# A change to a kernel

A Trainium2 kernel in raw Bass. Each change is traced through the code before it is run; then its result is given, and at the end why.

## The inputs

From the reference program:

~~~python
kernel_name = 'mk_gnn_ffn_d1_gnn_r8_0b0455'
~~~

The reference program's inputs, by name, type and shape:

~~~text
x: float32 [1250, 768]
src: int32 [20000]
dst: int32 [20000]
L0_gnn_W_fc: float32 [64, 64]
L0_gnn_attn_l: float32 [12, 64]
L0_gnn_attn_r: float32 [12, 64]
L0_gnn_W_res: float32 [64, 64]
L0_ffn_gate_w: float32 [32, 768]
L0_ffn_W1: float32 [32, 768, 256]
L0_ffn_b1: float32 [32, 256]
L0_ffn_W2: float32 [32, 256, 256]
L0_ffn_b2: float32 [32, 256]
L0_ffn_W3: float32 [32, 256, 256]
L0_ffn_b3: float32 [32, 256]
L0_ffn_Wl: float32 [32, 256, 768]
L0_ffn_bl: float32 [32, 768]
~~~

## The kernel

This version passes the check below. Parts that the changes do not touch are left out, as marked.

~~~python
from contextlib import ExitStack
import concourse.bass as bass
from concourse import mybir
ALU = mybir.AluOpType
ACT = mybir.ActivationFunctionType
AX = mybir.AxisListType
F32 = mybir.dt.float32
BF16 = mybir.dt.bfloat16
F16 = mybir.dt.float16
I32 = mybir.dt.int32
U32 = mybir.dt.uint32
RMAX = bass.bass_isa.ReduceOp.max
P = 128
SLOPE = 0.2
LN_EPS = 1e-5
WSLOTS = 4
BIAS1 = 4
BT = 4
SLOTS = 16
APB = 10
MAX_RANGE = 60.0
FAR = 8192.0
GROUPS = (0, 43, 60, 74, 86, 96, 105, 113, 121, 129, 136, 142, 149, 155, 157)
class Chain:
    def __init__(self, eng, sem):
        self.eng, self.sem, self.n = eng, sem, 0
    def link(self, ins):
        ins.then_inc(self.sem, 1)
        self.n = self.n + 1
        self.eng.wait_ge(self.sem, self.n)
def at_col(a, i):
    return a[:, i:i + 1] if isinstance(i, int) else a[:, bass.ds(i, 1)]
def at_mid(a, i):
    return a[:, i] if isinstance(i, int) else a[:, bass.ds(i, 1)].squeeze(1)
def run(eng, n, body, chain=None, links=0, first=False):
    n0 = chain.n if chain else 0
    if first:
        body(0, False)
    with eng.Fori(int(first), n - 1) as q:
        if chain:
            chain.n = n0 + q * links
        body(q, False)
    if chain:
        chain.n = n0 + (n - 1) * links
    body(n - 1, True)
def gnn_moe_kernel(nc, x, src, dst, W_fc, attn_l, attn_r, W_res, gate_w,
                   W1, b1, W2, b2, W3, b3, Wl, bl, out, h2_dram, y_dram, res_dram):
    N, F = x.shape
    H, D = attn_l.shape
    E = src.shape[0]
    NX, _, HID = W1.shape
    NT = -(-N // P)
    NP = NT * P
    LAST = N - (NT - 1) * P
    C6 = F // P
    HC = HID // P
    ET = E // P
    EREM = E - ET * P
    NE = ET + 1
    ETP = 160
    ET1 = ETP - P
    D1 = D + 1
    DX = D + 2
    FX = H * DX
    HH = H // 2
    OT = 2 * N // P
    NG = len(GROUPS) - 1
    NB = -(-NE // BT)
    RB = SLOTS // BT
    assert NT == 10 and F == 768 and H == 12 and D == 64 and NX == 32 and HID == 256
    assert GROUPS[-1] == NE and EREM == 32 and NP - N <= P
    h_dram = nc.dram_tensor("edge_rows", (NP, FX), F32, kind="Internal").ap()
    dm_dram = nc.dram_tensor("dst_cols", (NE * P,), BF16, kind="Internal").ap()
    with ExitStack() as ctx:
        def sb(name, shape, dt=F32):
            return ctx.enter_context(nc.sbuf_tensor(name, shape, dt))
        def sem(name):
            return ctx.enter_context(nc.semaphore(name))
        banks = [ctx.enter_context(nc.psum_tensor(f"bank{i}", [P, 512], F32)) for i in range(6)]
        duo = ctx.enter_context(nc.psum_tensor("duo", [P, 2, 512], F32))
# ... lines 81 to 100 left out
        base = xs[:, :].rearrange("p (t f) -> p t f", t=NT)
        hT = hres[:, :].rearrange("p (t c n) -> p t c n", t=NT, c=C6)
        G = ring[:, :].rearrange("p (s h e) -> p s h e", s=SLOTS, h=H)
# ... lines 104 to 112 left out
        gate_n = carve(ring, o, [F], parts=NX)
        bn = carve(ring, o + F, [3, HID], parts=NX)
        o += 2 * F
        bdn = carve(ring, o, [2, P])
        at = carve(ring, o + 2 * P, [C6, 2, 2])
# ... lines 118 to 131 left out
        def bias_bank(t, i):
            return banks[(1 + 2 * (t % 3) + i) % 6][:, 0:F // 2]
# ... lines 134 to 144 left out
        YR = 4
# ... lines 146 to 171 left out
        ident = sb("ident", [P, P])
        ones_f = sb("ones_f", [P, P])
        ones_b = sb("ones_b", [P, P], BF16)
        before = sb("before", [P, P], BF16)
        zeros = sb("zeros", [P, 1])
        iota_p = sb("iota_p", [P, P], F16)
        iota_c = sb("iota_c", [P, 1])
# ... lines 179 to 184 left out
        sd_t = sb("sd_t", [P, 2, ETP])
# ... lines 186 to 189 left out
        fd = sb("fd", [P, ETP])
        dd = sb("dd", [P, ETP])
        first = sb("first", [P, NG])
# ... lines 193 to 205 left out
        red = sb("red", [P, 4])
# ... lines 207 to 241 left out
        (const_ready, const2_ready, pool_chain, dve_chain, edges_zeroed, edges_in, gnnw_zeroed, gnnw_in,
# ... lines 243 to 250 left out
         slots_done, slots_ready, bias_done, base_ready, xg_zeroed, xg_turned, xgT_a, xgT_d,
         l1_done, g1_ready, l2_done, g2_ready, l3_done, z_ready, l4a_done, l4_done, ya_ready,
         yd_ready, gathers_begun, scatters_begun, rank_max_ready, rank_all_ready, flag3_ready,
         extra_step, ex_in_w, ex_in_x, ex_out, sum_ready, out_done) = [sem(n) for n in (
             "const_ready const2_ready pool_chain dve_chain edges_zeroed edges_in gnnw_zeroed gnnw_in "
             "small_in edges_float dmr_ready dm_out edges_turned first_spread first_taken si_ready ndm_ready "
             "bd_turned bd_ready bda_done bda_ready var1_ready sd1_ready h_ready h_turned hT_ready "
             "ft_done ft_ready h_out oht_ready red_ready red_turned top_ready top_spread flag2_ready "
# ... lines 259 to 263 left out
             "slots_done slots_ready bias_done base_ready xg_zeroed xg_turned xgT_a xgT_d "
             "l1_done g1_ready l2_done g2_ready l3_done z_ready l4a_done l4_done ya_ready "
             "yd_ready gathers_begun scatters_begun rank_max_ready rank_all_ready flag3_ready "
             "extra_step ex_in_w ex_in_x ex_out sum_ready out_done").split()]
        x_in = [sem(f"x_in{i}") for i in range(NT)]
        oht_in = [sem(f"oht_in{i}") for i in range(4)]
        g_in = [sem(f"g_in{i}") for i in range(RB)]
        h2_out = [sem(f"h2_out{i}") for i in range(2)]
        w_in = [sem(f"w_in{i}") for i in range(WSLOTS)]
# ... lines 273 to 276 left out
        WE = 3 * NE
        WT = WE + 5 + WH * H
        WEND = W0 + NT * WT
        XS = 58
        X0, XK = XS + 4 * 2 * NT + 5, 20
        OC = [(0, 40), (40, 80), (80, 120), (120, NE)]
        AB = [(a, min(NE, a + APB)) for a in range(0, NE, APB)]
        def group_of(j):
            return [g for g in range(NG) if GROUPS[g] <= j < GROUPS[g + 1]][0]
        def batch(b):
            return range(BT * b, min(NE, BT * b + BT))
        def batch_slots(b):
            k = BT * b % SLOTS
            return slice(k, k + len(batch(b)))
        def gathered(b):
            return sum(16 * len(batch(i)) for i in range(b % RB, b + 1, RB))
        def pair(g, i):
            return banks[2 + 2 * (g % 2) + i][:, 0:HH * D1].rearrange("p (h e) -> p h e", e=D1)
        block = ctx.enter_context(nc.Block())
        def rows(t):
            return LAST if t == NT - 1 else P
        def chunks(a, c):
            n = a.shape[-1] // P
            return a.rearrange("p (q c) -> p c q", c=n)[:, c, :]
        @block.sync
        def _(sp):
            sp.wait_ge(edges_zeroed, 2)
            for k, a in enumerate((src, dst)):
                sp.dma_start(edges[:, k, :], a[0:P * P].rearrange("(t e) -> t e", e=P)).then_inc(edges_in, 16)
                sp.dma_start(edges[0:ET - P, 2 + k, :],
                             a[P * P:ET * P].rearrange("(t e) -> t e", e=P)).then_inc(edges_in, 16)
                sp.dma_start(edges[ET - P:ET - P + 1, 2 + k, 0:EREM],
                             a[ET * P:E].rearrange("(t e) -> t e", t=1)).then_inc(edges_in, 16)
            for t in range(NT):
                sp.dma_start(base[0:rows(t), t, :], x[t * P:t * P + rows(t), :]).then_inc(x_in[t], 16)
            sp.dma_start(base[LAST:P, NT - 1, :], x[0:P - LAST, :]).then_inc(x_in[NT - 1], 16)
            sp.wait_ge(dmr_ready, 1)
            sp.dma_start(dm_dram[0:P * P].rearrange("(t e) -> t e", e=P), dmr[:, 0, :]).then_inc(dm_out, 16)
# ... lines 315 to 324 left out
            def load_expert(e, s):
                for tile, w in ((w1s, W1), (w2s, W2), (w3s, W3), (wls, Wl)):
                    w_e = w[e] if isinstance(e, int) else w[bass.ds(e, 1), :, :].squeeze(0)
                    sp.dma_start(tile[s].rearrange("p c m -> p (c m)"),
                                 w_e.rearrange("(p c) m -> p (c m)", p=P)).then_inc(w_in[s], 16)
# ... lines 330 to 345 left out
            with sp.If(sp.value_load(flags[0:1, 2:3]) > 0):
                with sp.Fori(0, OT) as j:
                    sp.wait_ge(extra_step, j * XK + (X0 + 1))
                    e = sp.snap(sp.value_load(at_col(ov_exi[0:1, :], j)), min_val=0, max_val=NX - 1)
                    for tile, w in ((w1s, W1), (w2s, W2), (w3s, W3), (wls, Wl)):
                        sp.dma_start(tile[0].rearrange("p c m -> p (c m)"),
                                     w[bass.ds(e, 1), :, :].squeeze(0)
                                     .rearrange("(p c) m -> p (c m)", p=P)).then_inc(ex_in_w, 16)
                sp.wait_ge(extra_step, X0 + OT * XK + 1)
            for i in range(2):
                sp.wait_ge(y_out[i], 16 * (NX // 2))
            for t in range(NT + YR - 1):
                if t < NT:
                    if t >= YR:
                        sp.wait_ge(sum_ready, t - YR + 1)
                    sp.dma_start(ypair[t % YR][0:rows(t), :],
                                 y_dram[2 * t * P:2 * (t * P + rows(t)), :]
                                 .rearrange("(p k) f -> p (k f)", k=2)).then_inc(ypair_in[t % YR], 16)
                u = t - (YR - 1)
                if u >= 0:
                    sp.wait_ge(sum_ready, u + 1)
                    sp.dma_start(out[u * P:u * P + rows(u), :], base[0:rows(u), u, :]).then_inc(out_done, 16)
            sp.wait_ge(out_done, 16 * NT)
        @block.gpsimd
        def _(pool):
            g = nc.gpsimd
            ch = Chain(pool, pool_chain)
            g.memset(edges[:, 2, :], 0).then_inc(edges_zeroed, 1)
            g.memset(edges[:, 3, :], N - 1).then_inc(edges_zeroed, 1)
            g.memset(bdn[:, :, :], 0.0).then_inc(gnnw_zeroed, 1)
            g.memset(at[:, :, :, :], 0.0).then_inc(gnnw_zeroed, 1)
            ch.link(g.memset(ident[:, :], 0.0))
            ch.link(g.affine_select(out=ident[:, :], in_=ident[:, :], compare_op=ALU.not_equal, fill=1.0,
                                    base=0, pattern=[[-1, P]], channel_multiplier=1))
            ch.link(g.memset(ones_f[:, :], 1.0))
            ch.link(g.iota(iota_p[:, :], pattern=[[1, P]], base=0, channel_multiplier=0,
                           allow_small_or_imprecise_dtypes=True))
            ch.link(g.iota(iota_c[:, :], pattern=[[0, 1]], base=0, channel_multiplier=1,
                           allow_small_or_imprecise_dtypes=True))
            ch.link(g.memset(zeros[:, :], 0.0))
# ... lines 386 to 394 left out
            ch.link(g.iota(pair_id[:, :], pattern=[[2 * P, NT], [1, 2]], base=1, channel_multiplier=2,
                           allow_small_or_imprecise_dtypes=True))
            ch.link(g.affine_select(out=valid[:, :], in_=ones_f[:, 0:1], compare_op=ALU.is_ge, fill=0.0,
                                    base=LAST - 1, pattern=[[0, 1]], channel_multiplier=-1))
            pool.sem_inc(const2_ready, 1)
            token_bound = pool.to_reg(NP - 1)
            row_bound = pool.to_reg(2 * NP - 1)
            pool.wait_ge(flag2_ready, 1)
            with pool.If(pool.value_load(flags[0:1, 1:2]) < 1):
# ... lines 404 to 430 left out
            def gather(e, b):
                ch.link(g.tensor_copy(gi[b][:, :], at_col(slot_g, e)))
                pool.sem_inc(gathers_begun, 1)
                g.indirect_dma_start(xg[b], None, h2_dram, bass.IndirectOffsetOnAxis(gi[b][:, 0:1], 0),
                                     bounds_check=token_bound, oob_is_err=False).then_inc(xg_in[b], 16)
            def scatter(e, b):
                ch.link(g.tensor_copy(so[b][:, :], at_col(slot_s, e)))
                pool.wait_ge(ya_ready, e + 1)
                pool.wait_ge(yd_ready, e + 1)
                pool.sem_inc(scatters_begun, 1)
                g.indirect_dma_start(y_dram, bass.IndirectOffsetOnAxis(so[b][:, 0:1], 0), ys[b], None,
                                     bounds_check=row_bound, oob_is_err=False).then_inc(y_out[b], 16)
            for s in range(WSLOTS):
                gather(s, s)
            def group(q, last):
                for s in range(WSLOTS):
                    e = q * WSLOTS + s
                    if not last:
                        pool.wait_ge(xg_turned, e + 1)
                        gather(e + WSLOTS, s)
                    pool.wait_ge(y_out[s % 2], q * 32 + 16 * (s // 2))
                    scatter(e, s % 2)
            run(pool, NX // WSLOTS, group, ch, 2 * WSLOTS, first=True)
            pool.wait_ge(flag3_ready, 1)
            with pool.If(pool.value_load(flags[0:1, 2:3]) > 0):
# ... lines 456 to 458 left out
                with pool.Fori(0, OT) as j:
# ... lines 460 to 465 left out
                    g.indirect_dma_start(xg[0], None, h2_dram, bass.IndirectOffsetOnAxis(gi[0][:, 0:1], 0),
                                         bounds_check=token_bound, oob_is_err=False).then_inc(ex_in_x, 16)
                    pool.wait_ge(extra_step, j * XK + (X0 + XK - 1))
                    pool.sem_inc(scatters_begun, 1)
                    g.indirect_dma_start(y_dram, bass.IndirectOffsetOnAxis(so[0][:, 0:1], 0), ys[0], None,
                                         bounds_check=row_bound, oob_is_err=False).then_inc(ex_out, 16)
                    pool.wait_ge(ex_out, j * 16 + 16)
                    pool.sem_inc(extra_step, 2)
        @block.vector
        def _(dve):
# ... lines 476 to 478 left out
            def norm(t, xin, hout, var_ready, sd_ready, done, meanwhile=None):
                for i in range(2):
                    link(v.bn_stats(bns[:, i, :], xin[:, i * F // 2:(i + 1) * F // 2]))
                dve.wait_ge(done, t)
                link(v.bn_aggr(mv[:, :], bns[:, :, :]))
                v.tensor_scalar(ve[:, :], mv[:, 1:2], LN_EPS, None, ALU.add).then_inc(var_ready, 1)
                if meanwhile:
                    meanwhile()
                dve.wait_ge(sd_ready, t + 1)
                link(v.reciprocal(rstd[:, :], sd[:, :]))
                v.tensor_scalar(hout, xin, mv[:, 0:1], rstd[:, 0:1], ALU.subtract, ALU.mult).then_inc(done, 1)
            def norm1(t, meanwhile=None):
                dve.wait_ge(x_in[t], 16 if t < NT - 1 else 32)
                if t >= 2:
                    dve.wait_ge(h_turned, t - 1)
                norm(t, base[:, t], ht[t % 2], var1_ready, sd1_ready, h_ready, meanwhile)
            def compare(k):
                lo, hi = OC[k]
                dve.wait_ge(oht_in[k], 16)
                v.tensor_scalar(ohT[:, lo:hi, :], ohT[:, lo:hi, :], iota_c[:, 0:1], None, ALU.is_equal)\
                    .then_inc(oht_ready, 1)
            dve.wait_ge(edges_in, 16 * 6)
            v.tensor_copy(edges_f[:, 0:2, :], edges[:, 0:2, :]).then_inc(edges_float, 1)
            v.tensor_copy(edges_f[:, 2:4, :], edges[:, 2:4, :]).then_inc(edges_float, 1)
            dve.wait_ge(edges_float, 2)
            link(v.tensor_single_scalar(edges[:, 1:4:2, :], edges[:, 1:4:2, :], P - 1, ALU.bitwise_and))
            v.tensor_copy(dmr[:, :, :], edges[:, 1:4:2, :]).then_inc(dmr_ready, 1)
            dve.wait_ge(edges_turned, 1)
            link(v.tensor_copy(sd_t[:, :, :], banks[0][:, 0:2 * ETP].rearrange("p (k t) -> p k t", k=2)))
            dve.sem_inc(first_taken, 1)
            v.tensor_copy(si[:, :], sd_t[:, 0, :]).then_inc(si_ready, 1)
            dve.wait_ge(const_ready, 1)
            norm1(0)
            dve.wait_ge(bd_turned, 1)
            v.tensor_copy(bd0[:, :, :], banks[0][:, 0:P].rearrange("p (b e) -> p b e", b=2)).then_inc(bd_ready, 1)
            v.tensor_copy(bd1[:, :], banks[0][:, P:2 * P]).then_inc(bd_ready, 1)
            dve.wait_ge(bd_ready, 2)
            v.tensor_copy(bdx[:, :, :].rearrange("p c (b e) -> p c b e", b=2)[:, :, :, 0:D],
                          bd0[:, :, :].unsqueeze(1).broadcast_to([P, C6, 2, D])).then_inc(bda_ready, 1)
            dve.wait_ge(bda_done, 1)
            for b in range(2):
                v.tensor_copy(bdx[:, :, DX * b + D:DX * b + DX],
                              banks[2][:, 0:4 * C6].rearrange("p (c k b) -> p c k b", c=C6, k=2)[:, :, :, b])\
                    .then_inc(bda_ready, 1)
            norm1(1)
            dve.wait_ge(first_spread, 1)
            link(v.tensor_copy(fd[:, :], banks[1][:, 0:ETP]))
            dve.sem_inc(first_taken, 1)
            for g in range(NG):
                ins = v.tensor_copy(first[:, g:g + 1], fd[:, GROUPS[g]:GROUPS[g] + 1])
            link(ins)
            link(v.memset(dd[:, :], 0.0))
            for g in range(NG):
                ins = v.tensor_scalar(dd[:, GROUPS[g]:GROUPS[g + 1]], sd_t[:, 1, GROUPS[g]:GROUPS[g + 1]],
                                      first[:, g:g + 1], None, ALU.subtract)
            link(ins)
            v.tensor_reduce(red[:, 2:3], dd[:, :], AX.X, ALU.max).then_inc(red_ready, 1)
            v.tensor_reduce(red[:, 3:4], dd[:, :], AX.X, ALU.min).then_inc(red_ready, 1)
            norm1(2)
            link(v.tensor_copy(dm_i[:, :], sd_t[:, 1, :]))
            link(v.tensor_single_scalar(dm_i[:, :], dm_i[:, :], P - 1, ALU.bitwise_and))
            link(v.tensor_scalar(ndm[:, :], dm_i[:, :], -1.0, None, ALU.mult))
            link(v.tensor_copy(dst_x[:, :], sd_t[:, 1, :]))
            for a in (ndm, dst_x):
                far = 1.0 if a is ndm else -1.0
                for lo, hi in ((EREM, 2 * EREM), (2 * EREM, P)):
                    v.memset(a[lo:hi, NE - 1:NE], far).then_inc(ndm_ready, 1)
            link(v.tensor_copy(first_i[:, :], first[:, :]))
            link(v.tensor_single_scalar(first_t[:, :], first_i[:, :], 7, ALU.logical_shift_right))
            link(v.tensor_copy(first_tf[:, :], first_t[:, :]))
            link(v.tensor_scalar(first_tf[:, :], first_tf[:, :], float(NT - 2), None, ALU.min))
            link(v.tensor_copy(first_t[:, :], first_tf[:, :]))
            link(v.scalar_tensor_tensor(first_r[:, :], first_tf[:, :], -float(P), first[:, :], ALU.mult, ALU.add))
            link(v.tensor_scalar(m0[:, :], first_r[:, :], iota_c[:, 0:1], None, ALU.is_le))
            link(v.tensor_scalar(m1[:, :], first_r[:, :], iota_c[:, 0:1], None, ALU.is_gt))
            for t in range(3, NT):
                norm1(t)
                if t >= NT - 4:
                    compare(t - (NT - 4))
            dve.wait_ge(small_turned, 1)
            v.tensor_copy(gateT[:, :, :], banks[1][:, 0:C6 * NX].rearrange("p (c n) -> p c n", c=C6))\
                .then_inc(smallT_ready, 1)
            v.tensor_copy(bT[:, :, :, :].rearrange("p k c n -> p (k c n)"),
                          banks[1][:, C6 * NX:C6 * NX + 3 * HC * NX]).then_inc(smallT_ready, 1)
            dve.wait_ge(ft_ready, 2 * NT)
            v.tensor_reduce(red[:, 0:1], ftx[:, :, :, D], AX.XY, ALU.max).then_inc(red_ready, 1)
            v.tensor_reduce(red[:, 1:2], ftx[:, :, :, D], AX.XY, ALU.min).then_inc(red_ready, 1)
            a2 = ftx[:, :, :, D + 1]
            link(v.tensor_copy(a2s[:, :, 0:H], a2))
# ... lines 568 to 589 left out
            def first_tile(g):
                return dve.value_load(first_t[0:1, g:g + 1], min_val=0, max_val=NT - 2)
            def prep(b, k):
# ... lines 593 to 602 left out
                elif k == 1:
                    dve.wait_ge(z_ready2, 3 * b + 1)
                    v.scalar_tensor_tensor(zb, zb, SLOPE, zb, ALU.mult, ALU.max).then_inc(z_ready2, 1)
                elif k == 2:
                    dve.wait_ge(z_ready2, 3 * b + 2)
                    v.tensor_tensor(zb, zb, m_dst[:, js[0]:js[-1] + 1, :], ALU.subtract).then_inc(z_ready2, 1)
            def weigh(j):
                k = j % SLOTS
                v.tensor_tensor(G[:, k, :, 0:D], G[:, k, :, 0:D],
                                G[:, k, :, D:D1].broadcast_to([P, H, D]), ALU.mult).then_inc(mult_done, 1)
            def add_group(g):
                t0 = first_tile(g)
                dve.wait_ge(edge_done, GROUPS[g + 1])
                if g:
                    dve.wait_ge(agg_added, 4 * g)
                for k, m in ((0, m0), (1, m1)):
                    for i in range(2):
                        a = agg4[:, bass.ds(t0 + k, 1), i * HH:(i + 1) * HH, :].squeeze(1)
                        v.scalar_tensor_tensor(a, pair(g, i), m[:, g:g + 1], a, ALU.mult, ALU.add)\
                            .then_inc(agg_added, 1)
            with dve.If(dve.value_load(flags[0:1, 1:2]) < 1):
# ... lines 624 to 632 left out
                def sums(k):
                    lo, hi = AB[k]
                    dve.wait_ge(s_done, k + 1)
                    v.tensor_reduce(s_dst[:, lo:hi, :],
                                    banks[k % 2][:, 0:4 * H * (hi - lo)]
                                    .rearrange("p (t k h) -> p t h k", k=4, h=H)[:, :, :, 0:3], AX.X, ALU.add)\
                        .then_inc(s_read, 1)
# ... lines 640 to 656 left out
                while done < NG:
                    add_group(done)
                    done += 1
                dve.wait_ge(agg_added, 4 * NG)
            with dve.Else():
                dve.wait_ge(h_out, 16 * NT)
                with dve.Fori(0, NT) as t:
# ... lines 664 to 678 left out
                    dve.wait_ge(wide_step, n + 4)
                    v.tensor_scalar(dst_x[:, :], dst_x[:, :], float(P), None, ALU.subtract).then_inc(wide_step, 1)
                    with dve.Fori(0, H) as h:
                        c = n + h * WH + 5
# ... lines 683 to 693 left out
                        dve.wait_ge(wide_step, c + 7)
                        v.tensor_reduce(m_row[:, :], p_row, AX.X, ALU.max).then_inc(wide_step, 1)
                        dve.wait_ge(wide_step, c + 8)
                        v.tensor_scalar(e_row, e_row, m_row[:, 0:1], 0.0, ALU.subtract, ALU.min)\
# ... lines 698 to 714 left out
            def x1_norm(t):
# ... lines 716 to 722 left out
                bt = base[:, t].rearrange("p (h e) -> p h e", e=D)
                v.scalar_tensor_tensor(bt, agg4[:, t, :, 0:D], 0.0, bt, ALU.max, ALU.add).then_inc(x1_ready, 1)
                dve.wait_ge(x1_ready, t + 1)
                if t >= 2:
# ... lines 727 to 730 left out
            def largest(t):
                dve.wait_ge(logits_read, t + 1)
                v.max(mx8[:, t, :], lg[:, t, :]).then_inc(maxed, 1)
                dve.wait_ge(maxed, t + 1)
                v.max_index(ix8[:, t, :], mx8[:, t, :], lg[:, t, :]).then_inc(maxed_index, 1)
# ... lines 736 to 741 left out
            v.tensor_tensor(ex[:, :, :], lg[:, :, :], mx8[:, :, 0:1].broadcast_to([P, NT, NX]), ALU.subtract)\
                .then_inc(ex_lg, 1)
            v.tensor_tensor(ex1[:, :], mx8[:, :, 1], mx8[:, :, 0], ALU.subtract).then_inc(ex_in, 1)
            link(v.tensor_copy(ixf[:, :, :], ix8[:, :, 0:2]))
            for k in range(2):
# ... lines 747 to 772 left out
            for k in range(2):
                link(v.tensor_tensor(rkm[:, :, :], mk[:, :, k, :], rk[:, :, :], ALU.mult))
                link(v.tensor_reduce(rank[:, :, k], rkm[:, :, :], AX.X, ALU.add))
            v.tensor_reduce(rank_max[:, :], rank[:, :, :], AX.XY, ALU.max).then_inc(rank_max_ready, 1)
            for n in range(2 * NT):
                if n >= 4:
# ... lines 779 to 791 left out
            def add_biases(ts):
                for t in ts:
                    dve.wait_ge(bias_done, t + 1)
                    for i in range(2):
                        v.tensor_tensor(base[:, t, i * F // 2:(i + 1) * F // 2],
                                        base[:, t, i * F // 2:(i + 1) * F // 2], bias_bank(t, i), ALU.add)\
                            .then_inc(base_ready, 1)
            add_biases(range(BIAS1))
            def turn(e, b):
                dve.wait_ge(xg_turned, e + 1)
                v.tensor_copy(xgT[b][:, 3:6, :], duo[:, 1, 0:3 * P].rearrange("p (c n) -> p c n", c=3))\
                    .then_inc(xgT_d, 1)
# ... lines 804 to 820 left out
                def then(ins):
                    ins.then_inc(extra_step, 1)
                    step[0] += 1
                    dve.wait_ge(extra_step, step[0])
# ... lines 825 to 891 left out
            for t in range(NT):
                dve.wait_ge(ypair_in[t % YR], 16 * (t // YR + 1))
                for k in range(2):
# ... lines 895 to 898 left out
                    else:
                        ins.then_inc(sum_ready, 1)
        @block.scalar
        def _(act):
            a = nc.scalar
            act.wait_ge(gnnw_zeroed, 2)
            for k, w in enumerate((W_fc, W_res)):
                for b in range(2):
                    act.dma_start(bdn[D * b:D * b + D, k, D * b:D * b + D], w).then_inc(gnnw_in, 16)
            with nc.allow_non_contiguous_dma(reason="attention vectors as columns"):
                for k, w in enumerate((attn_l, attn_r)):
                    for b in range(2):
                        act.dma_start(at[D * b:D * b + D, :, k, b],
                                      w.rearrange("(c b) e -> b e c", b=2)[b]).then_inc(gnnw_in, 16)
            act.dma_start(gate_n[:, :], gate_w).then_inc(small_in, 16)
            for k, w in enumerate((b1, b2, b3)):
                act.dma_start(bn[:, k, :], w).then_inc(small_in, 16)
            act.dma_start(bln[:, :], bl).then_inc(small_in, 16)
            def deviation(t, var_ready, sd_ready):
                act.wait_ge(var_ready, t + 1)
                a.activation(sd[:, :], ve[:, :], ACT.Sqrt).then_inc(sd_ready, 1)
            def turned(t):
                act.wait_ge(h_turned, t + 1)
                for i in range(2):
                    a.activation(hT[:, t, 3 * i:3 * i + 3, :],
                                 duo[:, i, 0:3 * P].rearrange("p (c n) -> p c n", c=3), ACT.Copy)\
                        .then_inc(hT_ready, 1)
            def rows_out(t):
                act.wait_ge(ft_done, t + 1)
                for i in range(2):
                    a.activation(ring[:, t * FX + i * FX // 2:t * FX + (i + 1) * FX // 2],
                                 banks[2 + 2 * (t % 2) + i][:, 0:FX // 2], ACT.Copy).then_inc(ft_ready, 1)
# ... lines 931 to 938 left out
            def one_hot(b):
                if b >= RB:
                    act.wait_ge(edge_done, BT * (b - RB + 1))
                js = batch(b)
                for j in js:
                    a.activation(ohr[:, j % SLOTS, :], iota_p[:, :], ACT.Abs, bias=ndm[:, j:j + 1])\
                        .then_inc(oh_made, 1)
                act.wait_ge(oh_made, js[-1] + 1)
                a.activation(ohr[:, batch_slots(b), :], ohr[:, batch_slots(b), :], ACT.Relu, scale=-1.0,
                             bias=ones_f[:, 0:1]).then_inc(oh_ready, 1)
            def weights(b):
                js = batch(b)
                act.wait_ge(z_ready2, 3 * b + 3)
                a.activation(G[:, batch_slots(b), :, D], z[:, b % 2, 0:len(js), :], ACT.Exp).then_inc(w_ready, 1)
            act.wait_ge(flag2_ready, 1)
            with act.If(act.value_load(flags[0:1, 1:2]) < 1):
                act.wait_ge(ndm_ready, 4)
                for k, (lo, hi) in enumerate(AB):
                    act.wait_ge(s_read, k + 1)
                    a.activation(m_dst[:, lo:hi, :],
# ... lines 959 to 986 left out
            def logits(t):
                act.wait_ge(logits_done, t + 1)
                a.activation(lg[:, t, :], banks[4 + t % 2][:, 0:NX], ACT.Copy).then_inc(logits_read, 1)
# ... lines 990 to 1010 left out
            def turn(e, b):
                act.wait_ge(xg_turned, e + 1)
                a.activation(xgT[b][:, 0:3, :], duo[:, 0, 0:3 * P].rearrange("p (c n) -> p c n", c=3), ACT.Copy)\
                    .then_inc(xgT_a, 1)
            def gelu1(e, b):
                for m in range(HC):
                    act.wait_ge(l1_done, e * 2 + (m + 1))
                    a.activation(hid[0][b][:, m, :], banks[m][:, 0:P], ACT.Gelu,
                                 bias=at_col(bT[:, 0, m, :], e)).then_inc(g1_ready, 1)
# ... lines 1020 to 1049 left out
        @block.tensor
        def _(pe):
            T = nc.tensor
            pe.wait_ge(const_ready, 1)
            pe.wait_ge(edges_float, 2)
            for k in range(2):
                T.transpose(banks[0][:, k * ETP:k * ETP + P], edges_f[:, k, :], ident[:, :])
                ins = T.transpose(banks[0][:, k * ETP + P:(k + 1) * ETP], edges_f[0:ET1, 2 + k, :], ident[0:ET1, 0:ET1])
            ins.then_inc(edges_turned, 1)
            pe.wait_ge(first_taken, 1)
            T.matmul(banks[1][:, 0:ETP], ones_f[0:1, :], sd_t[0:1, 1, :], start=True, stop=True)\
                .then_inc(first_spread, 1)
            pe.wait_ge(gnnw_in, 16 * (4 + 4))
            for k in range(2):
                ins = T.transpose(banks[0][:, k * P:(k + 1) * P], bdn[:, k, :], ident[:, :])
# ... lines 1065 to 1067 left out
            def transposes(tile, done):
                for c in range(C6):
                    ins = T.transpose(duo[:, c // 3, P * (c % 3):P * (c % 3) + P],
                                      tile(c), ident[:, :])
                ins.then_inc(done, 1)
            def turn1(t):
                pe.wait_ge(h_ready, t + 1)
                if t:
                    pe.wait_ge(hT_ready, 2 * t)
                transposes(lambda c: ht[t % 2][:, c * P:(c + 1) * P], h_turned)
            turn1(0)
            pe.wait_ge(bda_ready, 3)
            for t in range(NT):
                if t + 1 < NT:
                    turn1(t + 1)
                pe.wait_ge(hT_ready, 2 * t + 2)
                if t >= 2:
                    pe.wait_ge(ft_ready, 2 * t - 2)
                for c in range(C6):
                    n = 2 * DX * (c % 3)
                    ins = T.matmul(banks[2 + 2 * (t % 2) + c // 3][:, n:n + 2 * DX], hT[:, t, c, :], bdx[:, c, :],
                                   start=True, stop=True)
                ins.then_inc(ft_done, 1)
            pe.wait_ge(small_in, 16 * 5)
            pe.wait_ge(first_taken, 2)
            for c in range(C6):
                T.transpose(banks[1][:, c * NX:(c + 1) * NX], chunks(gate_n[:, :], c), ident[0:NX, 0:NX])
            for k in range(3):
                for c in range(HC):
                    n = (C6 + k * HC + c) * NX
                    ins = T.transpose(banks[1][:, n:n + NX], chunks(bn[:, k, :], c), ident[0:NX, 0:NX])
            ins.then_inc(small_turned, 1)
            pe.wait_ge(red_ready, 4)
            for i in range(4):
                ins = T.transpose(banks[0][0:1, i * P:(i + 1) * P], red[:, i:i + 1], ident[:, :])
            ins.then_inc(red_turned, 1)
            pe.wait_ge(smallT_ready, 2)
            pe.wait_ge(top_ready, 1)
            T.matmul(banks[1][:, 0:1], ones_f[0:1, :], r4[0:1, 0:1], start=True, stop=True).then_inc(top_spread, 1)
            pe.wait_ge(flag2_ready, 1)
            pe.wait_ge(a2s_ready, 1)
# ... lines 1109 to 1136 left out
                def count(i, n, at_start, at_stop):
                    pe.wait_ge(wide_step, n + i * 3 + 2)
                    for k in range(3):
                        m = min(512, NP - 512 * k)
                        ins = T.matmul(banks[k][:, 0:m], ohd, ohs[:, 512 * k:512 * k + m],
                                       start=at_start, stop=at_stop)
                    ins.then_inc(wide_step, 1)
# ... lines 1144 to 1174 left out
            def residual(t):
                if t >= 2:
                    pe.wait_ge(summed, 2 * t - 2)
                for c in range(C6):
                    n = P * (c % 3)
                    ins = T.matmul(banks[2 * (t % 2) + c // 3][:, n:n + P], hT[:, t, c, :], bd1[:, :],
                                   start=True, stop=True)
                ins.then_inc(res_done, 1)
            def turn2(t):
                pe.wait_ge(h2_ready, t + 1)
                if t:
                    pe.wait_ge(h2T_ready, 2 * t)
                transposes(lambda c: chunks(xg[t % 2], c), h2_turned)
# ... lines 1188 to 1219 left out
            def biases(ts):
                for t in ts:
                    if t >= 3:
                        pe.wait_ge(base_ready, 2 * (t - 2))
                    for i in range(2):
                        ins = T.matmul(bias_bank(t, i), gmT[:, t * P:(t + 1) * P],
                                       bln[:, i * F // 2:(i + 1) * F // 2], start=True, stop=True)
                    ins.then_inc(bias_done, 1)
            biases(range(BIAS1))
            pe.wait_ge(base_ready, 2 * BIAS1)
            def turn(e, q, s):
                pe.wait_ge(xg_in[s], q * 16 + 16)
                pe.wait_ge(xgT_a, e)
                pe.wait_ge(xgT_d, e)
                transposes(lambda c: chunks(xg[s], c), xg_turned)
            def layer1(e, s, b, m, q):
                if m == 0:
                    pe.wait_ge(w_in[s], q * 64 + 64)
                    pe.wait_ge(xgT_a, e + 1)
                    pe.wait_ge(xgT_d, e + 1)
                pe.wait_ge(g1_ready, e * 2 + (m - 1) if not isinstance(e, int) or e > 0 else 0)
                for c in range(C6):
                    ins = T.matmul(banks[m][:, 0:P], chunks(w1s[s][:, c, :], m), xgT[b][:, c, :],
                                   start=(c == 0), stop=(c == C6 - 1))
                ins.then_inc(l1_done, 1)
            def layer(w, xin, done):
                for m in range(HC):
                    for c in range(HC):
                        ins = T.matmul(banks[2 + m][:, 0:P], chunks(w[:, c, :], m), xin[:, c, :],
                                       start=(c == 0), stop=(c == HC - 1))
                    ins.then_inc(done, 1)
# ... lines 1251 to 1280 left out
            with pe.If(pe.value_load(flags[0:1, 2:3]) > 0):
# ... lines 1282 to 1285 left out
                with pe.Fori(0, OT) as j:
                    n = j * XK + (X0 + 1)
                    pe.wait_ge(extra_step, n + 2)
                    pe.wait_ge(ex_in_x, j * 16 + 16)
                    transposes(lambda c: chunks(xg[0], c), extra_step)
                    pe.wait_ge(extra_step, n + 5)
                    pe.wait_ge(ex_in_w, j * 64 + 64)
                    for m in range(HC):
                        for c in range(C6):
# ... lines 1295 to 1316 left out
_INS = ['x', 'src', 'dst', 'L0_gnn_W_fc', 'L0_gnn_attn_l', 'L0_gnn_attn_r', 'L0_gnn_W_res', 'L0_ffn_gate_w',
        'L0_ffn_W1', 'L0_ffn_b1', 'L0_ffn_W2', 'L0_ffn_b2', 'L0_ffn_W3', 'L0_ffn_b3', 'L0_ffn_Wl', 'L0_ffn_bl']
def kernel(**inputs):
# ... lines 1320 to 1325 left out
    for name in _INS:
        a = _np.ascontiguousarray(inputs[name])
        arrays[f"in_{name}"] = a
        args.append(nc.dram_tensor(f"in_{name}", a.shape, _mybir.dt.from_np(a.dtype), kind="ExternalInput").ap())
    n, f = inputs['x'].shape
    padded = -(-n // 128) * 128
    out = nc.dram_tensor("out", (n, f), _mybir.dt.float32, kind="ExternalOutput").ap()
    h2 = nc.dram_tensor("h2", (padded, f), _mybir.dt.float32, kind="Internal").ap()
    y = nc.dram_tensor("y", (2 * padded, f), _mybir.dt.float32, kind="Internal").ap()
    res = nc.dram_tensor("res", (padded, f), _mybir.dt.float32, kind="Internal").ap()
# ... lines 1336 to 1339 left out
~~~

## The check

Each version is built for the chip and then run in the instruction-level simulator with its race detector on. The run must end, and the outputs must be finite and agree with the reference within bounds. A version can fail by a data race, a semaphore race, a deadlock, NaN or inf, wrong values, a read of memory that it has not written, or a refusal by the build. The simulator fills memory that was never written with NaN and refuses most reads of bytes that still belong to an earlier tile.

## Change 1, to the kernel above

~~~diff
--- before.py
+++ after.py
@@ -251,7 +251,7 @@
          slots_done, slots_ready, bias_done, base_ready, xg_zeroed, xg_turned, xgT_a, xgT_d,
          l1_done, g1_ready, l2_done, g2_ready, l3_done, z_ready, l4a_done, l4_done, ya_ready,
          yd_ready, gathers_begun, scatters_begun, rank_max_ready, rank_all_ready, flag3_ready,
-         extra_step, ex_in_w, ex_in_x, ex_out, sum_ready, out_done) = [sem(n) for n in (
+         ident_ready, firsts_copied, dd_ready, extra_step, ex_in_w, ex_in_x, ex_out, sum_ready, out_done) = [sem(n) for n in (
              "const_ready const2_ready pool_chain dve_chain edges_zeroed edges_in gnnw_zeroed gnnw_in "
              "small_in edges_float dmr_ready dm_out edges_turned first_spread first_taken si_ready ndm_ready "
              "bd_turned bd_ready bda_done bda_ready var1_ready sd1_ready h_ready h_turned hT_ready "
@@ -264,7 +264,7 @@
              "slots_done slots_ready bias_done base_ready xg_zeroed xg_turned xgT_a xgT_d "
              "l1_done g1_ready l2_done g2_ready l3_done z_ready l4a_done l4_done ya_ready "
              "yd_ready gathers_begun scatters_begun rank_max_ready rank_all_ready flag3_ready "
-             "extra_step ex_in_w ex_in_x ex_out sum_ready out_done").split()]
+             "ident_ready firsts_copied dd_ready extra_step ex_in_w ex_in_x ex_out sum_ready out_done").split()]
         x_in = [sem(f"x_in{i}") for i in range(NT)]
         oht_in = [sem(f"oht_in{i}") for i in range(4)]
         g_in = [sem(f"g_in{i}") for i in range(RB)]
@@ -300,6 +300,9 @@
             return a.rearrange("p (q c) -> p c q", c=n)[:, c, :]
         @block.sync
         def _(sp):
+            def load_x(t):
+                sp.dma_start(base[0:rows(t), t, :], x[t * P:t * P + rows(t), :]).then_inc(x_in[t], 16)
+            load_x(0)
             sp.wait_ge(edges_zeroed, 2)
             for k, a in enumerate((src, dst)):
                 sp.dma_start(edges[:, k, :], a[0:P * P].rearrange("(t e) -> t e", e=P)).then_inc(edges_in, 16)
@@ -307,8 +310,8 @@
                              a[P * P:ET * P].rearrange("(t e) -> t e", e=P)).then_inc(edges_in, 16)
                 sp.dma_start(edges[ET - P:ET - P + 1, 2 + k, 0:EREM],
                              a[ET * P:E].rearrange("(t e) -> t e", t=1)).then_inc(edges_in, 16)
-            for t in range(NT):
-                sp.dma_start(base[0:rows(t), t, :], x[t * P:t * P + rows(t), :]).then_inc(x_in[t], 16)
+            for t in range(1, NT):
+                load_x(t)
             sp.dma_start(base[LAST:P, NT - 1, :], x[0:P - LAST, :]).then_inc(x_in[NT - 1], 16)
             sp.wait_ge(dmr_ready, 1)
             sp.dma_start(dm_dram[0:P * P].rearrange("(t e) -> t e", e=P), dmr[:, 0, :]).then_inc(dm_out, 16)
@@ -370,14 +373,15 @@
         def _(pool):
             g = nc.gpsimd
             ch = Chain(pool, pool_chain)
+            g.memset(at[:, :, :, :], 0.0).then_inc(gnnw_zeroed, 1)
+            g.memset(bdn[:, :, :], 0.0).then_inc(gnnw_zeroed, 1)
             g.memset(edges[:, 2, :], 0).then_inc(edges_zeroed, 1)
             g.memset(edges[:, 3, :], N - 1).then_inc(edges_zeroed, 1)
-            g.memset(bdn[:, :, :], 0.0).then_inc(gnnw_zeroed, 1)
-            g.memset(at[:, :, :, :], 0.0).then_inc(gnnw_zeroed, 1)
+            ch.link(g.memset(ones_f[:, :], 1.0))
             ch.link(g.memset(ident[:, :], 0.0))
             ch.link(g.affine_select(out=ident[:, :], in_=ident[:, :], compare_op=ALU.not_equal, fill=1.0,
                                     base=0, pattern=[[-1, P]], channel_multiplier=1))
-            ch.link(g.memset(ones_f[:, :], 1.0))
+            pool.sem_inc(ident_ready, 1)
             ch.link(g.iota(iota_p[:, :], pattern=[[1, P]], base=0, channel_multiplier=0,
                            allow_small_or_imprecise_dtypes=True))
             ch.link(g.iota(iota_c[:, :], pattern=[[0, 1]], base=0, channel_multiplier=1,
@@ -397,6 +401,14 @@
             ch.link(g.affine_select(out=valid[:, :], in_=ones_f[:, 0:1], compare_op=ALU.is_ge, fill=0.0,
                                     base=LAST - 1, pattern=[[0, 1]], channel_multiplier=-1))
             pool.sem_inc(const2_ready, 1)
+            pool.wait_ge(first_taken, 2)
+            for k in range(NG):
+                g.tensor_copy(first[:, k:k + 1], fd[:, GROUPS[k]:GROUPS[k] + 1]).then_inc(firsts_copied, 1)
+            g.memset(dd[:, NE:ETP], 0.0).then_inc(firsts_copied, 1)
+            pool.wait_ge(firsts_copied, NG + 1)
+            for k in range(NG):
+                g.tensor_scalar(dd[:, GROUPS[k]:GROUPS[k + 1]], sd_t[:, 1, GROUPS[k]:GROUPS[k + 1]],
+                                first[:, k:k + 1], None, ALU.subtract).then_inc(dd_ready, 1)
             token_bound = pool.to_reg(NP - 1)
             row_bound = pool.to_reg(2 * NP - 1)
             pool.wait_ge(flag2_ready, 1)
@@ -497,18 +509,18 @@
                 dve.wait_ge(oht_in[k], 16)
                 v.tensor_scalar(ohT[:, lo:hi, :], ohT[:, lo:hi, :], iota_c[:, 0:1], None, ALU.is_equal)\
                     .then_inc(oht_ready, 1)
+            norm1(0)
             dve.wait_ge(edges_in, 16 * 6)
             v.tensor_copy(edges_f[:, 0:2, :], edges[:, 0:2, :]).then_inc(edges_float, 1)
             v.tensor_copy(edges_f[:, 2:4, :], edges[:, 2:4, :]).then_inc(edges_float, 1)
             dve.wait_ge(edges_float, 2)
             link(v.tensor_single_scalar(edges[:, 1:4:2, :], edges[:, 1:4:2, :], P - 1, ALU.bitwise_and))
             v.tensor_copy(dmr[:, :, :], edges[:, 1:4:2, :]).then_inc(dmr_ready, 1)
+            norm1(1)
             dve.wait_ge(edges_turned, 1)
             link(v.tensor_copy(sd_t[:, :, :], banks[0][:, 0:2 * ETP].rearrange("p (k t) -> p k t", k=2)))
             dve.sem_inc(first_taken, 1)
             v.tensor_copy(si[:, :], sd_t[:, 0, :]).then_inc(si_ready, 1)
-            dve.wait_ge(const_ready, 1)
-            norm1(0)
             dve.wait_ge(bd_turned, 1)
             v.tensor_copy(bd0[:, :, :], banks[0][:, 0:P].rearrange("p (b e) -> p b e", b=2)).then_inc(bd_ready, 1)
             v.tensor_copy(bd1[:, :], banks[0][:, P:2 * P]).then_inc(bd_ready, 1)
@@ -520,20 +532,9 @@
                 v.tensor_copy(bdx[:, :, DX * b + D:DX * b + DX],
                               banks[2][:, 0:4 * C6].rearrange("p (c k b) -> p c k b", c=C6, k=2)[:, :, :, b])\
                     .then_inc(bda_ready, 1)
-            norm1(1)
             dve.wait_ge(first_spread, 1)
             link(v.tensor_copy(fd[:, :], banks[1][:, 0:ETP]))
             dve.sem_inc(first_taken, 1)
-            for g in range(NG):
-                ins = v.tensor_copy(first[:, g:g + 1], fd[:, GROUPS[g]:GROUPS[g] + 1])
-            link(ins)
-            link(v.memset(dd[:, :], 0.0))
-            for g in range(NG):
-                ins = v.tensor_scalar(dd[:, GROUPS[g]:GROUPS[g + 1]], sd_t[:, 1, GROUPS[g]:GROUPS[g + 1]],
-                                      first[:, g:g + 1], None, ALU.subtract)
-            link(ins)
-            v.tensor_reduce(red[:, 2:3], dd[:, :], AX.X, ALU.max).then_inc(red_ready, 1)
-            v.tensor_reduce(red[:, 3:4], dd[:, :], AX.X, ALU.min).then_inc(red_ready, 1)
             norm1(2)
             link(v.tensor_copy(dm_i[:, :], sd_t[:, 1, :]))
             link(v.tensor_single_scalar(dm_i[:, :], dm_i[:, :], P - 1, ALU.bitwise_and))
@@ -543,6 +544,15 @@
                 far = 1.0 if a is ndm else -1.0
                 for lo, hi in ((EREM, 2 * EREM), (2 * EREM, P)):
                     v.memset(a[lo:hi, NE - 1:NE], far).then_inc(ndm_ready, 1)
+            for t in range(3, NT):
+                norm1(t)
+                if t == NT - 2:
+                    compare(0)
+            compare(1)
+            dve.wait_ge(dd_ready, NG)
+            dve.wait_ge(const_ready, 1)
+            v.tensor_reduce(red[:, 2:3], dd[:, :], AX.X, ALU.max).then_inc(red_ready, 1)
+            v.tensor_reduce(red[:, 3:4], dd[:, :], AX.X, ALU.min).then_inc(red_ready, 1)
             link(v.tensor_copy(first_i[:, :], first[:, :]))
             link(v.tensor_single_scalar(first_t[:, :], first_i[:, :], 7, ALU.logical_shift_right))
             link(v.tensor_copy(first_tf[:, :], first_t[:, :]))
@@ -551,15 +561,13 @@
             link(v.scalar_tensor_tensor(first_r[:, :], first_tf[:, :], -float(P), first[:, :], ALU.mult, ALU.add))
             link(v.tensor_scalar(m0[:, :], first_r[:, :], iota_c[:, 0:1], None, ALU.is_le))
             link(v.tensor_scalar(m1[:, :], first_r[:, :], iota_c[:, 0:1], None, ALU.is_gt))
-            for t in range(3, NT):
-                norm1(t)
-                if t >= NT - 4:
-                    compare(t - (NT - 4))
+            compare(2)
             dve.wait_ge(small_turned, 1)
             v.tensor_copy(gateT[:, :, :], banks[1][:, 0:C6 * NX].rearrange("p (c n) -> p c n", c=C6))\
                 .then_inc(smallT_ready, 1)
             v.tensor_copy(bT[:, :, :, :].rearrange("p k c n -> p (k c n)"),
                           banks[1][:, C6 * NX:C6 * NX + 3 * HC * NX]).then_inc(smallT_ready, 1)
+            compare(3)
             dve.wait_ge(ft_ready, 2 * NT)
             v.tensor_reduce(red[:, 0:1], ftx[:, :, :, D], AX.XY, ALU.max).then_inc(red_ready, 1)
             v.tensor_reduce(red[:, 1:2], ftx[:, :, :, D], AX.XY, ALU.min).then_inc(red_ready, 1)
@@ -902,14 +910,14 @@
         def _(act):
             a = nc.scalar
             act.wait_ge(gnnw_zeroed, 2)
-            for k, w in enumerate((W_fc, W_res)):
-                for b in range(2):
-                    act.dma_start(bdn[D * b:D * b + D, k, D * b:D * b + D], w).then_inc(gnnw_in, 16)
             with nc.allow_non_contiguous_dma(reason="attention vectors as columns"):
                 for k, w in enumerate((attn_l, attn_r)):
                     for b in range(2):
                         act.dma_start(at[D * b:D * b + D, :, k, b],
                                       w.rearrange("(c b) e -> b e c", b=2)[b]).then_inc(gnnw_in, 16)
+            for k, w in enumerate((W_fc, W_res)):
+                for b in range(2):
+                    act.dma_start(bdn[D * b:D * b + D, k, D * b:D * b + D], w).then_inc(gnnw_in, 16)
             act.dma_start(gate_n[:, :], gate_w).then_inc(small_in, 16)
             for k, w in enumerate((b1, b2, b3)):
                 act.dma_start(bn[:, k, :], w).then_inc(small_in, 16)
@@ -950,6 +958,7 @@
                 js = batch(b)
                 act.wait_ge(z_ready2, 3 * b + 3)
                 a.activation(G[:, batch_slots(b), :, D], z[:, b % 2, 0:len(js), :], ACT.Exp).then_inc(w_ready, 1)
+            act.wait_ge(const_ready, 1)
             act.wait_ge(flag2_ready, 1)
             with act.If(act.value_load(flags[0:1, 1:2]) < 1):
                 act.wait_ge(ndm_ready, 4)
@@ -1050,7 +1059,7 @@
         @block.tensor
         def _(pe):
             T = nc.tensor
-            pe.wait_ge(const_ready, 1)
+            pe.wait_ge(ident_ready, 1)
             pe.wait_ge(edges_float, 2)
             for k in range(2):
                 T.transpose(banks[0][:, k * ETP:k * ETP + P], edges_f[:, k, :], ident[:, :])
@@ -1080,6 +1089,16 @@
             for t in range(NT):
                 if t + 1 < NT:
                     turn1(t + 1)
+                if t == 6:
+                    pe.wait_ge(small_in, 16 * 5)
+                    pe.wait_ge(first_taken, 2)
+                    for c in range(C6):
+                        T.transpose(banks[1][:, c * NX:(c + 1) * NX], chunks(gate_n[:, :], c), ident[0:NX, 0:NX])
+                    for k in range(3):
+                        for c in range(HC):
+                            n = (C6 + k * HC + c) * NX
+                            ins = T.transpose(banks[1][:, n:n + NX], chunks(bn[:, k, :], c), ident[0:NX, 0:NX])
+                    ins.then_inc(small_turned, 1)
                 pe.wait_ge(hT_ready, 2 * t + 2)
                 if t >= 2:
                     pe.wait_ge(ft_ready, 2 * t - 2)
@@ -1088,15 +1107,6 @@
                     ins = T.matmul(banks[2 + 2 * (t % 2) + c // 3][:, n:n + 2 * DX], hT[:, t, c, :], bdx[:, c, :],
                                    start=True, stop=True)
                 ins.then_inc(ft_done, 1)
-            pe.wait_ge(small_in, 16 * 5)
-            pe.wait_ge(first_taken, 2)
-            for c in range(C6):
-                T.transpose(banks[1][:, c * NX:(c + 1) * NX], chunks(gate_n[:, :], c), ident[0:NX, 0:NX])
-            for k in range(3):
-                for c in range(HC):
-                    n = (C6 + k * HC + c) * NX
-                    ins = T.transpose(banks[1][:, n:n + NX], chunks(bn[:, k, :], c), ident[0:NX, 0:NX])
-            ins.then_inc(small_turned, 1)
             pe.wait_ge(red_ready, 4)
             for i in range(4):
                 ins = T.transpose(banks[0][0:1, i * P:(i + 1) * P], red[:, i:i + 1], ident[:, :])
~~~

### Trace

1. Inventory, in diff order.
   - Semaphore tuple and name string: `ident_ready`, `firsts_copied`, `dd_ready` added before `extra_step` in both.
   - sync: `load_x(0)` goes ahead of `edges_zeroed`; the loop runs 1..9. Touches `base`, `x_in`.
   - gpsimd start: `at` and `bdn` memsets first, then `edges`; `ones_f` before `ident`; `ident_ready` raised before the iotas.
   - gpsimd after `const2_ready`: `first`, `dd` computed from `fd`, `sd_t`.
   - vector: `norm1(0)`, `norm1(1)` earlier; group work removed; `compare(0..3)` redistributed; the `const_ready` wait moved to after `compare(1)`.
   - scalar: small DMAs reordered; a `const_ready` wait before `flag2_ready`.
   - tensor: first wait is `ident_ready`; gate and bias transposes into `banks[1]` move to t == 6.

2. Names. Both lists insert the three names in the same order at the same place, so each variable gets its own semaphore and the later ones keep their pairing.

3. `load_x(0)`. `base[0:128, 0, :]` is written once and raises `x_in[0]` to 16; the DVE waits for 16. The last tile still gets 16 + 16 = 32, matching `16 if t < NT - 1 else 32`. The printed lines show no earlier writer of `base`; lines 104 to 144 and 386 to 394 are left out.

4. gpsimd memsets. Could a DMA into `bdn` or `at` run before its zero? `act.wait_ge(gnnw_zeroed, 2)` needs both. The edge DMAs need `edges_zeroed` at 2. The reordered scalar DMAs still give 16 * 8 to `gnnw_in`, and PE waits for exactly 128.

5. PE start. PE uses `ident` and then `ones_f[0:1, :]` for `first_spread`. `ones_f` and both `ident` writes are chain links, so Pool has waited for each before `pool.sem_inc(ident_ready, 1)`. These two are covered. `iota_p` and `iota_c` are written after that increment, so `ident_ready` says nothing about them.

6. Early DVE order. `norm1(0)` and `norm1(1)` have t < 2, so neither needs `h_turned`. `norm` waits `sd_ready` for t + 1, which needs `deviation(1)` on ACT before the DVE reaches `first_taken` 1. Would ACT first need `turned(0)`? That would close a cycle through PE's `first_taken` wait. The ACT call order is in lines 931 to 938, left out, so this remains open.
   Shared scratch: `ve` is rewritten only after `sd_ready` of the previous tile; `mv` is guarded by `dve.wait_ge(done, t)`; `sd` is read by a linked reciprocal before the next `var_ready`. No overlap.

7. Pool group work. `pool.wait_ge(first_taken, 2)` follows linked copies of `sd_t` and `fd`. Fourteen copies plus one memset give `firsts_copied` 15 = NG + 1. The memset covers columns 157..159 and the groups cover 0..156, so all 160 columns of `dd` are written. The scalar operand `first[:, k:k+1]` is fp32 in SBUF, produced by Pool and waited for by semaphore, which the Trainium skill's GPSIMD page asks for when cores might differ. No PSUM operand occurs. `dd_ready` reaches 14 and the DVE waits for 14 before the reductions and before `first_i` reads `first`. Inside the generator body the loop variable is `k`, so `g` stays `nc.gpsimd`.

8. PE at t == 6. It needs `small_in` 80 (five DMAs) and `first_taken` 2, which the DVE raises before `norm1(2)`; no cycle appears. `banks[1]` was last read by the linked `fd` copy. The loop matmuls use banks 2..5 and `duo`. The next write of `banks[1]`, `top_spread`, waits `smallT_ready` 2. The bank is safe.

9. `compare`. Its body reads `iota_c[:, 0:1]` as a pointer scalar:
   `v.tensor_scalar(ohT[:, lo:hi, :], ohT[:, lo:hi, :], iota_c[:, 0:1], None, ALU.is_equal)`.
   Pool writes `iota_c` with a linked iota after `ident_ready`. Previously the DVE executed `dve.wait_ge(const_ready, 1)` before `norm1(0)`, covering every compare. Now the loop calls `compare(0)` when t == 8, `compare(1)` follows t == 9, and only then come `dd_ready` and `const_ready`.

10. Does another path order the iota before `compare(0)`? The DVE's earlier waits on other engines and DMAs, one at a time:
   - `x_in` comes from sync loads; `edges_in` depends on `edges_zeroed`, which precedes the iotas on Pool.
   - `sd1_ready` comes from ACT, whose printed Pool wait so far is `gnnw_zeroed`; its new `const_ready` wait is later.
   - `edges_turned`, `bd_turned`, `bda_done`, `first_spread` and `h_turned` come from PE, whose printed Pool wait is `ident_ready`, also before the iotas.
   - `oht_in[0]` comes from a load of the destination columns; the printed chain is `dmr_ready` (DVE) then `dm_out`. Lines 315 to 324 are left out, and a Pool-derived wait there is not visible.
   - `first_taken` runs DVE to Pool, the wrong direction.
   None carries the completion of the `iota_c` write. The Trainium overview states that engines run in parallel and synchronise only through semaphores, so a late time of day is no order.

11. Remaining uses. `m0` and `m1` read `iota_c` after the wait. `compare(2)` and `compare(3)` follow it too. `one_hot` on ACT reads `iota_p` after the new `const_ready` wait. PE's later constants follow `red_ready` 4, raised by the DVE after its wait. Only `compare(0)` and `compare(1)` are exposed.

12. Weighing. In time the iota should finish long before t == 8, so values would probably be right, but the write by Pool and read by DVE have no printed ordering edge, which a race detector should report. The possible ACT cycle of step 6 rests on unseen lines and ranks below. The forecast is a data race on `iota_c`, met at `compare(0)`; a hidden wait could still close it.

Verdict before the run: it fails with a data race (chance of passing: 24 in 100).

### Result

The version failed with a data race.

~~~text
RaceCondition: Single-core race (core 0)
READ(iota_c) without proper synchronization with prior op WRITE(iota_c) which is Pool instruction #14, but this READ is only synchronized with Pool instructions through #12.
Prior Instruction I-307 :  PL Iota wait:S[pool_chain]>=4 out=[dt.float32@iota_c_set:[[1, 128], [1, 1]]] pattern=[[0, 1]] base=0 channel_multiplier=1  update:S[pool_chain]++1
Current Instruction I-1129 : DVE TensorScalarPtr wait:S[oht_in0]>=16 out=[dt.bfloat16@aggw_set:[[23792, 128], [1, 5120]]] in=[dt.bfloat16@aggw_set:[[23792, 128], [1, 5120]], dt.float32@iota_c_set:[[1, 128], [1, 1]]] op0=AluOpType.is_equal reverse0=False op1=AluOpType.bypass reverse1=False apply_transpose=False is_tensor_scalar_addr=False is_scalar_tensor_tensor=False is_tensor_tensor_scan=False negate_second_output=False  update:S[oht_ready]++1
~~~

## Trying a fix

Steps 9 and 10 found this fault: I-307 is the linked iota into `iota_c`, Pool #14, and I-1129 is `compare(0)`, synchronized only through #12. Its wait on `oht_in0` does not carry the iota. `compare(1)` shares the slip, so `const_ready` must be waited for before `compare(0)`.

~~~diff
--- before.py
+++ after.py
@@ -548,8 +548,8 @@
                 norm1(t)
                 if t == NT - 2:
+                    dve.wait_ge(const_ready, 1)
                     compare(0)
             compare(1)
             dve.wait_ge(dd_ready, NG)
-            dve.wait_ge(const_ready, 1)
             v.tensor_reduce(red[:, 2:3], dd[:, :], AX.X, ALU.max).then_inc(red_ready, 1)
             v.tensor_reduce(red[:, 3:4], dd[:, :], AX.X, ALU.min).then_inc(red_ready, 1)
~~~

The moved wait orders the `iota_c` write before all four compares and before `m0` and `m1`. Pool needs no new DVE event for `const_ready`: the increment likely lies in the left-out lines before `const2_ready`, ahead of Pool's wait for `first_taken`, so no cycle should arise. The count stays 1. The remaining risk is a second race, among the early norms or Pool's group work, that the first report hid. Chance of passing: 86 in 100.

The patched version passed the check.

The run confirms that one wait ahead of `compare(0)` removes the reported race and that no cycle or second fault shows in the simulator; the patched version was not run on a chip. It cures the fault with a real edge and keeps the rest of the change, giving up only the placement of the wait behind `compare(1)`. Directly before `for t in range(3, NT):` would also serve. The forecast's place for the `const_ready` increment rests on left-out lines.

## Why change 1 failed

Before the change, `dve.wait_ge(const_ready, 1)` ahead of `norm1(0)` protected every compare by DVE program order. The deciding rule, that engines are ordered only through semaphores, is in the Trainium skill's architecture overview. On a chip no semaphore forbids the stale read; whether one would occur was not run.

The trace in hindsight. Steps 9 and 10 decided it, and both hold: the first found the compares ahead of the wait, the second checked that none of the DVE waits it lists carries the write. Step 6 left an ACT cycle open on left-out lines; the patched version keeps that order and ends in the simulator, so no deadlock occurs in that run. Step 10's `oht_in` chain also rested on left-out lines; the message settles that it brings no edge to the iota. Step 3's unseen writer of `base` is likewise not reported in the passing run.

To carry over. When a broad readiness wait is moved later, list every constant each consumer reads before the new wait, scalar operands inside helpers such as `compare` included, and find the semaphore that covers each.
